# A change to a kernel

A Trainium2 kernel in Tile. Each change is traced through the code before it is run; then its result is given, and at the end why.

## The inputs

The reference program's inputs, by name, type and shape:

~~~text
x: float32 [8, 256, 256]
ctx_1024: float32 [8, 77, 256]
fside_Bx16xSxS2_0: float32 [8, 16, 256, 77]
fside_SxS2_0: float32 [256, 77]
mask_BxS2_bf0: bool [8, 77]
mask_BxS2_bk0: bool [8, 77]
L0_attn_W_in: float32 [1024, 256]
L0_attn_W_conv: float32 [512, 1, 4]
L0_attn_b_conv: float32 [512]
L0_attn_W_out: float32 [256, 512]
L0_attn_fA_log: float32 [512, 16]
L0_attn_fD: float32 [512]
L0_attn_fWx: float32 [96, 512]
L0_attn_fWdt: float32 [512, 64]
L0_attn_fbdt: float32 [512]
L0_attn_bA_log: float32 [512, 16]
L0_attn_bD: float32 [512]
L0_attn_bWx: float32 [96, 512]
L0_attn_bWdt: float32 [512, 64]
L0_attn_bbdt: float32 [512]
L0_xattn_ln_m_g: float32 [256]
L0_xattn_ln_m_b: float32 [256]
L0_xattn_ln_l_g: float32 [256]
L0_xattn_ln_l_b: float32 [256]
L0_xattn_Wq: float32 [256, 1024]
L0_xattn_Wkv: float32 [256, 2048]
L0_xattn_Wout: float32 [1024, 256]
L0_ffn_router_w: float32 [256, 8]
L0_ffn_router_b: float32 [8]
L0_ffn_sw1: float32 [256, 512]
L0_ffn_sb1: float32 [512]
L0_ffn_sw2: float32 [512, 256]
L0_ffn_sb2: float32 [256]
L0_ffn_rw1: float32 [8, 256, 512]
L0_ffn_rb1: float32 [8, 512]
L0_ffn_rw2: float32 [8, 512, 256]
L0_ffn_rb2: float32 [8, 256]
L1_attn_w_qkv: float32 [256, 768]
L1_attn_w_pre: float32 [16, 16]
L1_attn_w_post: float32 [16, 16]
L1_attn_w_out: float32 [256, 256]
L1_attn_b_out: float32 [256]
L1_xattn_Wq: float32 [256, 256]
L1_xattn_bq: float32 [256]
L1_xattn_Wk: float32 [256, 256]
L1_xattn_bk: float32 [256]
L1_xattn_Wv: float32 [256, 256]
L1_xattn_bv: float32 [256]
L1_xattn_Wo: float32 [256, 256]
L1_xattn_bo: float32 [256]
L1_ffn_Wq: float32 [4, 256, 256]
L1_ffn_bq: float32 [4, 256]
L1_ffn_Wk: float32 [4, 256, 256]
L1_ffn_bk: float32 [4, 256]
L1_ffn_Wv: float32 [4, 256, 256]
L1_ffn_bv: float32 [4, 256]
L1_ffn_Wg1: float32 [256, 128]
L1_ffn_bg1: float32 [128]
L1_ffn_Wg2: float32 [128, 4]
L1_ffn_bg2: float32 [4]
L1_ffn_Wo: float32 [256, 256]
L1_ffn_bo: float32 [256]
L2_attn_Wq: float32 [256, 256]
L2_attn_Wk: float32 [256, 256]
L2_attn_Wv: float32 [256, 256]
L2_attn_Wo: float32 [256, 256]
L2_xattn_ln_x_g: float32 [256]
L2_xattn_ln_x_b: float32 [256]
L2_xattn_ln_l_g: float32 [256]
L2_xattn_ln_l_b: float32 [256]
L2_xattn_q_gamma: float32 [64]
L2_xattn_k_gamma: float32 [64]
L2_xattn_W_q: float32 [256, 256]
L2_xattn_W_kv: float32 [256, 512]
L2_xattn_W_out: float32 [256, 256]
L2_xattn_b_out: float32 [256]
L2_ffn_k0: bool [512, 1024]
L2_ffn_k1: bool [1024, 1024]
L2_ffn_k2: bool [1024, 256]
L2_ffn_s0: float32 []
L2_ffn_s1: float32 []
L2_ffn_s2: float32 []
L3_attn_g1: float32 [256]
L3_attn_g2: float32 [256]
L3_attn_W_lin: float32 [256, 256]
L3_attn_b_lin: float32 [256]
L3_attn_W_conv: float32 [256, 256]
L3_attn_b_conv: float32 [256]
L3_attn_W_lin2: float32 [256, 256]
L3_attn_b_lin2: float32 [256]
L3_attn_Wa: float32 [256, 256]
L3_attn_ba: float32 [256]
L3_attn_Wx: float32 [256, 256]
L3_attn_bx: float32 [256]
L3_attn_Lam: float32 [256]
L3_attn_W1: float32 [256, 256]
L3_attn_b1: float32 [256]
L3_attn_W2: float32 [256, 256]
L3_attn_b2: float32 [256]
L3_attn_W3: float32 [256, 256]
L3_attn_b3: float32 [256]
L3_xattn_wq: float32 [256, 16, 64]
L3_xattn_wk: float32 [256, 16, 64]
L3_xattn_wv: float32 [256, 16, 64]
L3_xattn_wo: float32 [16, 64, 256]
L3_xattn_bo: float32 [256]
L3_ffn_w_up: float32 [1024, 256]
L3_ffn_w_down: float32 [256, 1024]
~~~

## The kernel

This version passes the check below. Parts that the changes do not touch are left out, as marked.

~~~python
from contextlib import ExitStack
import numpy as np
import concourse.bass as bass
import concourse.tile as tile
from concourse import mybir
F32 = mybir.dt.float32
U8 = mybir.dt.uint8
I32 = mybir.dt.int32
AF = mybir.ActivationFunctionType
ALU = mybir.AluOpType
AX = mybir.AxisListType
PSUM = bass.MemoryType.PSUM
DRAM = bass.MemoryType.DRAM
B, S, D = 8, 256, 256
C = 77
NB = 4
H = 16
BIG = 1e30
AHEAD = 4000
class Pack:
    def __init__(self):
        self.parts, self.at, self.n = [], {}, 0
    def add(self, name, a):
        a = np.asarray(a)
        shape = a.shape[1:]
        a = a.reshape(a.shape[0], -1)
        if a.shape[0] < 128:
            a = np.concatenate([a, np.zeros((128 - a.shape[0], a.shape[1]), a.dtype)], 0)
        self.at[name] = (self.n, shape)
        self.parts.append(a)
        self.n += a.shape[1]
    def mat(self, name, w):
        k, m = w.shape
        self.add(name, w.reshape(k // 128, 128, m).transpose(1, 0, 2))
    def col(self, name, v):
        self.add(name, v.reshape(-1, 128).T)
    def array(self):
        return np.ascontiguousarray(np.concatenate(self.parts, 1))
class View:
    def __init__(self, t, at):
        self.t, self.at = t, at
    def __getitem__(self, name):
        off, shape = self.at[name]
        n = int(np.prod(shape))
        v = self.t[:, off : off + n]
        if len(shape) == 2:
            v = v.rearrange("p (a b) -> p a b", a=shape[0])
        elif len(shape) == 3:
            v = v.rearrange("p (a b c) -> p a b c", a=shape[0], b=shape[1])
        return v
def constants():
# ... lines 52 to 71 left out
    k.add("row", p[:, None].astype(f))
    k.add("slots", np.broadcast_to(np.arange(32, dtype=f)[None, :], (128, 32)))
    k.add("slotrows", np.broadcast_to(np.arange(8, dtype=f)[None, :] * f(128), (128, 8)))
    for n in (8, 4):
# ... lines 76 to 78 left out
def apart(v, fill=0.0):
    w = np.zeros((*v.shape[:-1], H, 32), np.float32)
    w[..., :16] = v.reshape(*v.shape[:-1], H, 16)
    w[..., 16] = fill
    return w.reshape(*v.shape[:-1], H * 32)
def alibi():
    i, j = np.arange(128)[:, None], np.arange(128)[None, :]
    dist = np.concatenate([j - i, j + np.where(i < 64, 64, 128) - (i + 128)], 1)
    mask = np.where((dist <= 0) & (dist >= -64), 0, -BIG).astype(np.float32)
    slope = (2.0 ** (-(np.arange(H) + 1) * (8.0 / H))).astype(np.float32)
    return (dist.astype(np.float32)[:, None, :] * slope[None, :, None] + mask[:, None, :]).astype(np.float32)
def swap_halves(w):
    k, m = w.shape
    return w.reshape(k, m // 16, 2, 8)[:, :, ::-1, :].reshape(k, m)
def layout(a):
    arrays, at = {}, {}
    def put(name, pack):
        arrays[name], at[name] = pack.array(), pack.at
    def rows(name, *pairs):
        place, n = {}, 0
        for key, v in pairs:
            place[key] = (n, np.asarray(v).shape)
            n += np.asarray(v).size
        arrays[name] = np.concatenate([np.asarray(v).reshape(1, -1) for _, v in pairs], 1)
        at[name] = place
# ... lines 104 to 182 left out
    p.add("gq", np.tile(a[n + "q_gamma"], 2).reshape(128, 1))
    p.add("gk", np.tile(a[n + "k_gamma"], 2).reshape(128, 1))
# ... lines 185 to 211 left out
def pairs_of(t):
    return t.rearrange("p (b t) -> p b t", b=2)
class Base:
    def __init__(self, ctx, tc, d, at):
        self.tc, self.nc, self.d, self.at = tc, tc.nc, d, at
        nc = tc.nc
        const = ctx.enter_context(tc.tile_pool(name="const", bufs=1, side="left"))
        self.dram = ctx.enter_context(tc.tile_pool(name="dram", bufs=1, space=DRAM))
        n = d["consts"].shape[1]
        ct = const.tile([128, n], F32, name="consts")
        nc.sync.dma_start(ct, d["consts"])
        self.k = View(ct, at["consts"])
        self.neghalf = const.tile([128, 8], F32, name="neghalf")
# ... lines 225 to 227 left out
        for blk in range(NB):
            t = const.tile([128, 4, D], F32, name=f"x{blk}")
            nc.sync.dma_start(t, xd[:, 4 * blk : 4 * blk + 4, :])
            self.x.append(t)
class Net:
    def __init__(self, base, blks, side):
        self.base, self.blks, self.side = base, blks, side
        self.tc, self.nc, self.d, self.at = base.tc, base.nc, base.d, base.at
        self.k, self.neghalf = base.k, base.neghalf
        self.ident = self.k["ident"]
        self.turn = 0
    def scope(self, **psum):
        es = ExitStack()
        def pool(name, n, **kw):
            return es.enter_context(
                self.tc.tile_pool(name=f"{name}_{self.side}", bufs=n, side=self.side, reuse_waits="tile", **kw)
            )
        self.work = pool("work", 1)
        self.small = pool("small", 2)
        self.ps = {k: pool(k, n, space=PSUM) for k, n in psum.items()}
        return es
    def weights(self, i, split=1):
        src = self.d[f"w{i}"]
        n = src.shape[1]
        m = self.d[f"r{i}"].shape[1] if f"r{i}" in self.d and src.dtype != U8 else 0
        t = self.work.tile([128, n + m], src.dtype, name=f"w{i}")
        step = -(-n // split)
        for j in range(0, n, step):
            e = min(n, j + step)
            self.nc.sync.dma_start(t[:, j:e], src[:, j:e])
        w = View(t[:, :n], self.at[f"w{i}"])
        if not m:
            return w
        return w, self.row_biases(i, t[:, n : n + m])
    def row_biases(self, i, t):
        src = self.d[f"r{i}"]
        self.nc.sync.dma_start(t, src.to_broadcast([128, src.shape[1]]))
        return View(t, self.at[f"r{i}"])
    def context(self, kind, blk):
        t = self.work.tile([128, 2, 2 * C], F32, name="ctx_" + kind)
        self.nc.sync.dma_start(t, self.base.ctx[kind][:, :, 2 * blk * C : 2 * (blk + 1) * C])
        return t
    def bank(self, pool="mm"):
        return self.ps[pool].tile([128, 512], F32, name=pool, tag=pool)
    def copy(self, out, in_):
        self.turn = (self.turn + 1) % 3
        if self.turn:
            self.nc.scalar.copy(out, in_)
        else:
            self.nc.vector.tensor_copy(out, in_)
    def mms(self, out, pairs):
        pairs = list(pairs)
        for n, (lhs, rhs) in enumerate(pairs):
            self.nc.tensor.matmul(out, lhsT=lhs, rhs=rhs, start=n == 0, stop=n == len(pairs) - 1)
    def together(self, products):
        with self.tc.manual_schedule(engines={mybir.EngineType.PE}):
            for n, (out, lhs, rhs, start, stop, at) in enumerate(products):
                with self.tc.high_priority(offset=AHEAD) if n else ExitStack():
                    self.nc.tensor.matmul(out, lhsT=lhs, rhs=rhs, start=start, stop=stop, tile_position=at)
    def norm(self, srcs, out, rows=128):
        nc, n = self.nc, len(srcs)
        mv = self.small.tile([128, n, 2], F32, name="mv", tag=f"mv{n}")
        for i, s in enumerate(srcs):
            st = self.small.tile([128, 6], F32, name="st", tag="st")
            nc.vector.bn_stats(st[:rows], s)
            nc.vector.bn_aggr(mv[:rows, i, :], st[:rows])
        ve = self.small.tile([128, n], F32, name="ve", tag=f"ve{n}")
        nc.vector.tensor_scalar(ve[:rows], mv[:rows, :, 1], 1e-5, None, ALU.add)
        rs = self.small.tile([128, n], F32, name="rs", tag=f"rs{n}")
# ... lines 297 to 311 left out
                nc.vector.tensor_scalar(o, p, gain[:, kc : kc + 1], None, ALU.mult)
            else:
                nc.vector.tensor_scalar(o, p, gain[:, kc : kc + 1], bias[:, kc : kc + 1], ALU.mult, ALU.add)
    def x(self, blk, i):
        return self.base.x[blk][:, i, :]
    def normed(self, blk):
        xn = self.work.tile([128, 4, D], F32, name="xn")
        self.norm([self.x(blk, i) for i in range(4)], xn)
        return xn
    def normed_turned(self, blk, bufs=2):
        xn = self.normed(blk)
        xt = self.work.tile([128, 2, 512], F32, name="xt", bufs=bufs)
        self.turned(xn, [xt[:, kc, :] for kc in range(2)])
        return xt
    def add_rows(self, blk, bias):
        xs = self.base.x[blk]
        self.nc.gpsimd.tensor_tensor(xs, xs, bias.unsqueeze(1).to_broadcast([128, 4, D]), ALU.add)
    def add_product(self, blk, i, pairs):
        ps = self.bank()[:, :D]
        self.mms(ps, pairs)
        xs = self.x(blk, i)
        self.nc.vector.tensor_tensor(xs, ps, xs, ALU.add)
    def project(self, blk, b, ao, w):
        for i in range(2):
            self.add_product(
                blk, 2 * b + i, [(ao[:, c, i * 128 : i * 128 + 128], w[:, c, :]) for c in range(ao.shape[1])]
            )
    def reciprocal(self, v, n):
        r = self.small.tile([128, n], F32, name="rc", tag=f"rc{n}")
        self.nc.vector.reciprocal(r, v)
        return r
    def ranks(self, p, n, m, rank):
        nc = self.nc
        for i in range(n):
            mine = p[:, i, :].unsqueeze(2).to_broadcast([128, m, m])
            other = p[:, i, :].unsqueeze(1).to_broadcast([128, m, m])
            gt = self.small.tile([128, m, m], F32, name="gt", tag=f"gt{m}")
            eq = self.small.tile([128, m, m], F32, name="eq", tag=f"eq{m}")
            nc.vector.tensor_tensor(gt, other, mine, ALU.is_gt)
            nc.vector.tensor_tensor(eq, other, mine, ALU.is_equal)
            nc.vector.tensor_tensor(eq, eq, self.k[f"before{m}"].rearrange("p (a b) -> p a b", a=m), ALU.mult)
            nc.vector.tensor_tensor(gt, gt, eq, ALU.add)
            nc.vector.tensor_reduce(rank[:, i, :], gt, AX.X, ALU.add)
    def top2(self, p, n, m, of):
        rank = self.small.tile([128, n, m], F32, name="rank", tag=f"rank{m}")
        self.ranks(p, n, m, rank)
        w = self.small.tile([128, n, m], F32, name="top", tag=f"top{m}")
        self.nc.vector.scalar_tensor_tensor(w, rank, 1.5, of, ALU.is_lt, ALU.mult)
        return w
    def softmax_small(self, lg, n, m):
        nc = self.nc
        mx = self.small.tile([128, n], F32, name="smx", tag=f"smx{n}")
        nc.vector.tensor_reduce(mx, lg, AX.X, ALU.max)
        nc.vector.tensor_tensor(lg, lg, mx.unsqueeze(2).to_broadcast([128, n, m]), ALU.subtract)
        nc.scalar.activation(lg, lg, AF.Exp)
        sm = self.small.tile([128, n], F32, name="ssm", tag=f"ssm{n}")
        nc.vector.tensor_reduce(sm, lg, AX.X, ALU.add)
        r = self.reciprocal(sm, n)
        nc.vector.tensor_tensor(lg, lg, r.unsqueeze(2).to_broadcast([128, n, m]), ALU.mult)
def context(base):
    net = Net(base, range(NB), "left")
    nc = net.nc
    base.ctx = {kind: base.dram.tile([128, 2, B * C], F32, name="ctx_" + kind) for kind in ("raw", "nrm")}
    with net.scope(mm=4):
        rows = net.work.tile([C, B, D], F32, name="rows")
        nc.sync.dma_start(rows, net.d["ctx"].rearrange("b s c -> s b c"))
        z = net.work.tile([C, B, D], F32, name="z")
        net.norm([rows[:, b, :] for b in range(B)], z, rows=C)
        for src, kind in ((rows, "raw"), (z, "nrm")):
            dst = net.work.tile([128, 2, B * C], F32, name="turned_" + kind)
            for kc in range(2):
                for g in range(2):
                    ps = net.bank()
                    for j in range(4):
                        nc.tensor.transpose(
                            ps[:, j * C : j * C + C],
                            src[:, 4 * g + j, kc * 128 : kc * 128 + 128],
                            net.ident[:C, :C],
                        )
                    net.copy(dst[:, kc, g * 4 * C : (g + 1) * 4 * C], ps[:, : 4 * C])
            nc.sync.dma_start(base.ctx[kind], dst)
def ssm(net):
    nc = net.nc
    deep = 2 if net.side == "left" else 1
    with net.scope(mm=2, y=1):
        work = net.work
        w = net.weights(0, 3)
        neg_a, skip = {}, work.tile([128, 4], F32, name="skip")
        for d in "fb":
            e = work.tile([128, 4, 16], F32, name=f"nega_{d}")
            nc.scalar.activation(e, w[d + "A"], AF.Exp)
            nc.vector.tensor_scalar(e, e, -1.0, None, ALU.mult)
            neg_a[d] = e
        nc.vector.tensor_tensor(skip, w["fD"], w["bD"], ALU.add)
        for blk in net.blks:
            xt = net.normed_turned(blk, bufs=deep)
            u = work.tile([128, 4, 2, S], F32, name="u", bufs=deep)
            for c in range(4):
                ps = net.bank()
                net.mms(ps, [(w["W_in"][:, k, c * 128 : c * 128 + 128], xt[:, k, :]) for k in range(2)])
                u0 = work.tile([128, 2, 3 + S], F32, name="u0", bufs=2)
                nc.gpsimd.memset(u0[:, :, 0:3], 0.0)
                nc.scalar.copy(u0[:, :, 3:], pairs_of(ps))
                acc = work.tile([128, 2, S], F32, name="acc", bufs=2)
                nc.vector.tensor_scalar(
                    acc, u0[:, :, 0:S], w["conv"][:, c, 0:1], w["b_conv"][:, c : c + 1], ALU.mult, ALU.add
                )
                for k in range(1, 4):
                    nc.vector.scalar_tensor_tensor(
                        acc, u0[:, :, k : k + S], w["conv"][:, c, k : k + 1], acc, ALU.mult, ALU.add
                    )
                nc.scalar.activation(u[:, c], acc, AF.Silu)
                yield
            dbc, rows = {}, {}
            for d in "fb":
                ps = net.bank()
                net.mms(pairs_of(ps[:96]), [(w[d + "Wx"][:, c, :], u[:, c]) for c in range(4)])
                dbc[d] = work.tile([96, 512], F32, name="dbc_" + d, bufs=deep)
                nc.scalar.copy(dbc[d], ps[:96])
                rows[d] = net.base.dram.tile([32, 512], F32, name=f"rows{blk}{d}")
                nc.sync.dma_start(rows[d], dbc[d][64:96])
            yield
            for b in range(2):
                tok = slice(b * S, (b + 1) * S)
                y = [net.ps["y"].tile([128, 512], F32, name=f"y{c}") for c in range(2)]
                for d in "fb":
                    dl = work.tile([128, 4, S], F32, name="dl", bufs=2)
                    du = work.tile([128, 4, S], F32, name="du", bufs=2)
                    for c in range(0, 4, 2):
                        ps = net.bank()
                        for n in range(2):
                            cols = slice((c + n) * 128, (c + n) * 128 + 128)
                            net.mms(ps[:, n * S : (n + 1) * S], [(w[d + "Wdt"][:64, cols], dbc[d][:64, tok])])
                        nc.vector.tensor_tensor(
                            dl[:, c : c + 2, :],
                            pairs_of(ps),
                            w[d + "bdt"][:, c : c + 2].unsqueeze(2).to_broadcast([128, 2, S]),
                            ALU.add,
                        )
                    nc.vector.scalar_tensor_tensor(du, dl, -1.0, dl, ALU.mult, ALU.min)
                    nc.scalar.activation(du, du, AF.Exp)
                    nc.scalar.activation(du, du, AF.Ln, bias=1.0)
                    nc.vector.scalar_tensor_tensor(dl, dl, 0.0, du, ALU.max, ALU.add)
                    nc.gpsimd.tensor_tensor(du, dl, u[:, :, b], ALU.mult)
                    first = 0 if d == "f" else S - 1
                    nc.vector.memset(dl[:, :, first : first + 1], BIG)
                    order = slice(None) if d == "f" else slice(None, None, -1)
                    by_state = rows[d].rearrange("(k n) t -> n k t", k=2)
                    yield
                    for n in range(16):
                        if n % 2 == 0:
                            bc = work.tile([128, 2, 2, S], F32, name="rep", bufs=1 + deep)
                            for m in range(2):
                                nc.sync.dma_start(
                                    bc[:, m], by_state[n + m : n + m + 1, :, tok].to_broadcast([128, 2, S])
                                )
                        for c in range(2):
                            st = net.bank()
                            for m in range(2):
                                nc.scalar.activation(
                                    st[:, m * S : (m + 1) * S],
                                    dl[:, 2 * c + m, :],
                                    AF.Exp,
                                    scale=neg_a[d][:, 2 * c + m, n : n + 1],
                                )
                            both = [128, 2, S]
                            db = work.tile([128, 512], F32, name="db", bufs=3)
                            nc.gpsimd.tensor_tensor(
                                pairs_of(db),
                                du[:, 2 * c : 2 * c + 2, :],
                                bc[:, n % 2, 0, :].unsqueeze(1).to_broadcast(both),
                                ALU.mult,
                            )
                            nc.vector.tensor_tensor_scan(
                                st[:, order], st[:, order], db[:, order], 0.0, ALU.mult, ALU.add
                            )
                            hc = work.tile([128, 512], F32, name="hc", bufs=3)
                            nc.vector.tensor_tensor(
                                pairs_of(hc),
                                pairs_of(st),
                                bc[:, n % 2, 1, :].unsqueeze(1).to_broadcast(both),
                                ALU.mult,
                            )
                            nc.tensor.matmul(
                                y[c],
                                lhsT=net.ident,
                                rhs=hc,
                                start=d == "f" and n == 0,
                                stop=d == "b" and n == 15,
                            )
                            yield
                g = work.tile([128, 4, S], F32, name="g")
                for c in range(4):
                    nc.vector.scalar_tensor_tensor(
                        g[:, c, :],
                        u[:, c, b],
                        skip[:, c : c + 1],
                        y[c // 2][:, c % 2 * S : (c % 2 + 1) * S],
                        ALU.mult,
                        ALU.add,
                    )
                for c in range(0, 4, 2):
                    ps = net.bank()
                    for n in range(2):
                        cols = slice(512 + (c + n) * 128, 640 + (c + n) * 128)
                        net.mms(ps[:, n * S : (n + 1) * S], [(w["W_in"][:, k, cols], xt[:, k, tok]) for k in range(2)])
                    res = work.tile([128, 2, S], F32, name="res", bufs=deep)
                    nc.scalar.activation(res, pairs_of(ps), AF.Silu)
                    nc.vector.scalar_tensor_tensor(
                        g[:, c : c + 2, :], res, 0.5, g[:, c : c + 2, :], ALU.mult, ALU.mult
                    )
                net.project(blk, b, g, w["W_out"])
                yield
def joined(net, blk, w, names):
    nc = net.nc
    gm, bm, gl, bl = (w[k] for k in names)
    ctx = net.context("nrm", blk)
    xn = net.normed(blk)
    net.norm([xn[:, i, :] for i in range(4)], xn)
    kv = net.work.tile([128, 2, 2, C + S], F32, name="kv")
    net.turned(xn, [kv[:, kc, :, C:] for kc in range(2)], gl, bl)
    for kc in range(2):
        nc.vector.tensor_scalar(
            kv[:, kc, :, :C],
            ctx[:, kc, :].rearrange("p (b t) -> p b t", b=2),
            gm[:, kc : kc + 1],
            bm[:, kc : kc + 1],
            ALU.mult,
            ALU.add,
        )
    return kv
NK = C + S
CH = NK // 3
def perceive(net, c, q, k, v, mask, av):
    nc = net.nc
    pv = net.work.tile([CH, 2, 3, S], F32, name="pv", bufs=2)
    for i in range(2):
        sc = net.ps["sc"].tile([128, 2, 512], F32, name="sc")
        net.together(
            (
                sc[:, e, :NK],
                q[64 * e : 64 * e + 64, i * 128 : i * 128 + 128],
                k[64 * e : 64 * e + 64, :],
                True,
                True,
                (64 * e, 0),
            )
            for e in (1, 0)
        )
        if mask is not None:
            nc.vector.tensor_tensor(
                sc[:, :, :C], sc[:, :, :C], mask.unsqueeze(1).to_broadcast([128, 2, C]), ALU.add
            )
        nm = net.small.tile([128, 2], F32, name="pnm", tag="pnm", bufs=3)
        nc.vector.tensor_reduce(nm, sc[:, :, :NK], AX.X, ALU.max, negate=True)
        sm = net.small.tile([128, 2], F32, name="psm", tag="psm", bufs=3)
        ex = net.work.tile([128, 2, NK], F32, name="pex", bufs=2)
        for e in range(2):
            nc.scalar.activation(
                ex[:, e, :], sc[:, e, :NK], AF.Exp, bias=nm[:, e : e + 1], accum_out=sm[:, e : e + 1]
            )
        r = net.small.tile([128, 2], F32, name="prc", tag="prc", bufs=3)
        nc.vector.reciprocal(r, sm)
        for e in range(2):
            nc.vector.tensor_scalar(ex[:, e, :], ex[:, e, :], r[:, e : e + 1], None, ALU.mult)
        for e in range(2):
            pt = net.bank()
            for j in range(3):
                nc.tensor.transpose(pt[:CH, j * 128 : j * 128 + 128], ex[:, e, j * CH : (j + 1) * CH], net.ident)
            net.copy(pv[:, e, :, i * 128 : i * 128 + 128], pt[:CH, :384].rearrange("p (j t) -> p j t", j=3))
    net.together(
        (av[64 * e : 64 * e + 64, :], v[:, j, e * 64 : e * 64 + 64], pv[:, e, j, :], j == 0, j == 2, (0, 64 * e))
        for j in range(3)
        for e in (1, 0)
    )
def perceiver16(net):
    nc = net.nc
    with net.scope(mm=1, sc=1, av=1):
        w = net.weights(1, 4)
        for blk in net.blks:
            kv = joined(net, blk, w, ("ln_m_g", "ln_m_b", "ln_l_g", "ln_l_b"))
            yield
            for b in range(2):
                v = net.work.tile([CH, 3, 1024], F32, name="v")
                for n in range(2):
                    for j in range(3):
                        ps = net.bank()
                        net.mms(
                            ps[:CH],
                            [
                                (
                                    kv[:, kc, b, j * CH : (j + 1) * CH],
                                    w["Wkv"][:, kc, 1024 + n * 512 : 1536 + n * 512],
                                )
                                for kc in range(2)
                            ],
                        )
                        net.copy(v[:, j, n * 512 : n * 512 + 512], ps[:CH])
                        yield
                ao = net.work.tile([128, 8, S], F32, name="ao")
                for c in range(8):
                    cs = slice(c * 128, c * 128 + 128)
                    q = net.work.tile([128, S], F32, name="q", bufs=3)
                    k = net.work.tile([128, NK], F32, name="k", bufs=3)
                    ps = net.bank()[:, :S]
                    net.mms(ps, [(w["Wq"][:, kc, cs], kv[:, kc, b, C:]) for kc in range(2)])
                    nc.scalar.mul(q, ps, 0.125)
                    ps = net.bank()[:, :NK]
                    net.mms(ps, [(w["Wkv"][:, kc, cs], kv[:, kc, b, :]) for kc in range(2)])
                    net.copy(k, ps)
                    yield
                    if c % 2 == 0:
                        av = net.bank("av")
                    perceive(net, c, q, k, v[:, :, cs], None, pairs_of(av)[:, c % 2])
                    if c % 2 == 1:
                        net.copy(ao[:, c - 1 : c + 1, :], pairs_of(av))
                    yield
                net.project(blk, b, ao, w["Wo"])
                yield
def moe(net):
    nc = net.nc
    nt = 4 * len(net.blks)
    ns = 2 * nt + 7
    with net.scope(mm=2, o=2):
        es = net.work
        w, r = net.weights(2)
        table, results = net.base.slots[net.side]
        zero = es.tile([128, D], F32, name="zero")
        nc.gpsimd.memset(zero, 0.0)
        nc.sync.dma_start(
            table.rearrange("(s p) c -> p s c", p=128), zero.unsqueeze(1).to_broadcast([128, ns, D])
        )
        ones = es.tile([128, 128], F32, name="ones")
        nc.gpsimd.memset(ones, 1.0)
        probs = es.tile([128, nt, 8], F32, name="probs")
        rank = es.tile([128, nt, 8], F32, name="rank")
        top = es.tile([128, nt, 8], F32, name="top")
        xns, xts = [], []
        for n, blk in enumerate(net.blks):
            xn = es.tile([128, 4, D], F32, name="xn", bufs=len(net.blks))
            net.norm([net.x(blk, i) for i in range(4)], xn)
            xt = es.tile([128, 2, 512], F32, name="xt", bufs=len(net.blks))
            net.turned(xn, [xt[:, kc, :] for kc in range(2)])
            xns.append(xn)
            xts.append(xt)
            ps = net.bank()
            for i in range(4):
                net.mms(
                    ps[:, i * 8 : i * 8 + 8],
                    [(xt[:, kc, i * 128 : i * 128 + 128], w["router"][:, kc, :]) for kc in range(2)],
                )
            p = probs[:, 4 * n : 4 * n + 4, :]
            nc.vector.tensor_tensor(
                p,
                ps[:, :32].rearrange("p (i e) -> p i e", i=4),
                r["router_b"].unsqueeze(1).to_broadcast([128, 4, 8]),
                ALU.add,
            )
            net.softmax_small(p, 4, 8)
            net.ranks(p, 4, 8, rank[:, 4 * n : 4 * n + 4, :])
            net.add_rows(blk, r["sb2"])
            yield
        nc.vector.scalar_tensor_tensor(top, rank, 1.5, probs, ALU.is_lt, ALU.mult)
        rows, gate, which = places(net, nt, ns, ones, rank, probs)
        spread = []
        for t in range(nt):
            for k in range(2):
                spread.append(
                    nc.gpsimd.indirect_dma_start(
                        table,
                        bass.IndirectOffsetOnAxis(ap=rows[:, k, t : t + 1], axis=0),
                        xns[t // 4][:, t % 4, :],
                        None,
                    )
                )
        apart_from_each_other(net, spread)
        yield
        def shared(n):
            blk, xt = net.blks[n], xts[n]
            h = es.tile([128, 4, 512], F32, name="h")
            for c in range(4):
                ps = net.bank()
                net.mms(ps, [(w["sw1"][:, kc, c * 128 : c * 128 + 128], xt[:, kc, :]) for kc in range(2)])
                nc.scalar.activation(h[:, c, :], ps, AF.Gelu, bias=w["sb1"][:, c : c + 1])
                yield
            for i in range(4):
                pairs = [(h[:, c, i * 128 : i * 128 + 128], w["sw2"][:, c, :]) for c in range(4)]
                o = net.bank("o")
                nc.tensor.transpose(o[:8, 256:384], top[:, 4 * n + i, :], net.ident)
                tw = es.tile([8, 128], F32, name="tw", bufs=2)
                nc.vector.tensor_copy(tw, o[:8, 256:384])
                pairs.append((tw, w["rb2"][:8, :]))
                net.mms(o[:, :D], pairs)
                xs = net.x(blk, i)
                nc.vector.tensor_tensor(xs, o[:, :D], xs, ALU.add)
                yield
        for n in range(len(net.blks)):
            yield from shared(n)
        for s in range(ns):
            we = es.tile([128, 2052], F32, name="we", bufs=3)
            nc.gpsimd.indirect_dma_start(
                we, None, net.d["experts"], bass.IndirectOffsetOnAxis(ap=which[:, s : s + 1], axis=0)
            )
            w1 = we[:, :1024].rearrange("p (k m) -> p k m", k=2)
            w2 = we[:, 1024:2048].rearrange("p (k m) -> p k m", k=4)
            xs = es.tile([128, D], F32, name="xs", bufs=3)
            read_after(net, nc.sync.dma_start(xs, table[s * 128 : s * 128 + 128, :]), spread)
            ps = net.bank()
            for kc in range(2):
                nc.tensor.transpose(ps[:, kc * 128 : kc * 128 + 128], xs[:, kc * 128 : kc * 128 + 128], net.ident)
            xt = es.tile([128, 2, 128], F32, name="xst", bufs=2)
            nc.vector.tensor_copy(xt, ps[:, :256].rearrange("p (k t) -> p k t", k=2))
            ps = net.bank()
            h = es.tile([128, 4, 128], F32, name="hs", bufs=2)
            for c in range(4):
                cols = slice(c * 128, c * 128 + 128)
                net.mms(ps[:, cols], [(w1[:, kc, cols], xt[:, kc, :]) for kc in range(2)])
            for c in range(4):
                nc.scalar.activation(
                    h[:, c, :], ps[:, c * 128 : c * 128 + 128], AF.Gelu, bias=we[:, 2048 + c : 2049 + c]
                )
            yield
            o = net.bank("o")[:, :D]
            net.mms(o, [(h[:, c, :], w2[:, c, :]) for c in range(4)])
            ys = es.tile([128, D], F32, name="ys", bufs=2)
            net.copy(ys, o)
            nc.sync.dma_start(results[s * 128 : s * 128 + 128, :], ys)
            yield
        for t in range(nt):
            xs = net.x(net.blks[t // 4], t % 4)
            for k in range(2):
                got = es.tile([128, D], F32, name="got", bufs=4)
                nc.gpsimd.indirect_dma_start(
                    got, None, results, bass.IndirectOffsetOnAxis(ap=rows[:, k, t : t + 1], axis=0)
                )
                nc.vector.scalar_tensor_tensor(xs, got, gate[:, k, t : t + 1], xs, ALU.mult, ALU.add)
            yield
def places(net, nt, ns, ones, rank, probs):
    nc, es, k = net.nc, net.work, net.k
    sel = es.tile([128, 2, nt, 8], F32, name="sel")
    for n in range(2):
        nc.vector.tensor_scalar(sel[:, n], rank, float(n), None, ALU.is_equal)
    cum = es.tile([128, nt + 1, 8], F32, name="cum")
    nc.vector.memset(cum[:, 0, :], 0.0)
    for t in range(nt):
        nc.vector.scalar_tensor_tensor(cum[:, t + 1, :], rank[:, t, :], 1.5, cum[:, t, :], ALU.is_lt, ALU.add)
    mine = es.tile([128, nt, 8], F32, name="mine")
    nc.vector.tensor_scalar(mine, rank, 1.5, None, ALU.is_lt)
    ps = net.bank()
    flat = lambda v: v.rearrange("p t e -> p (t e)")
    net.mms(ps[:, : nt * 8], [(k["ahead"], flat(mine)), (ones, flat(cum[:, :nt, :]))])
    net.mms(ps[:, nt * 8 : nt * 8 + 8], [(ones, cum[:, nt, :])])
    cube = [128, 8, 8]
    t = es.tile(cube, F32, name="cube")
    count = es.tile([128, 3, 8], F32, name="count")
# ... lines 767 to 781 left out
    pos = es.tile([128, nt, 8], F32, name="pos")
# ... lines 783 to 790 left out
    gate = es.tile([128, 2, nt], F32, name="gate")
    at = es.tile([128, 2, nt], F32, name="at")
    rows = es.tile([128, 2, nt], I32, name="rows")
    each = es.tile([128, 2, nt, 8], F32, name="each")
# ... lines 795 to 798 left out
    nc.vector.tensor_tensor(count[:, 2, :], count[:, 2, :], count[:, 1, :], ALU.add)
    wide = [128, ns, 8]
    past = es.tile(wide, F32, name="past")
    nc.vector.tensor_tensor(
        past,
        k["slots"][:, :ns].unsqueeze(2).to_broadcast(wide),
        count[:, 2, :].unsqueeze(1).to_broadcast(wide),
        ALU.is_ge,
    )
    expert = es.tile([128, ns], F32, name="expert")
# ... lines 809 to 811 left out
    which = es.tile([128, ns], I32, name="which")
    nc.vector.tensor_copy(which, expert)
    return rows, gate, which
def apart_from_each_other(net, writes):
    key = f"spread_{net.side}"
    for ins in writes:
        net.tc.add_to_no_dep_group(key, ins.ins)
        net.tc.declare_no_dep(ins.ins, group=key, reason="rows of their own")
def read_after(net, read, writes):
    for ins in writes:
        net.tc.add_manual_dep(
            read.ins,
            ins.ins.name,
            mybir.DependencyInfo(mybir.DependencyClass.Sync, mybir.DependencyReason.DATA),
            reason="written by it",
        )
def roped(net, xt, w, rot, c0, out):
    nc = net.nc
    both = [128, 2, S]
    for c in range(2):
        cols = slice(c0 + c * 128, c0 + c * 128 + 128)
        t = out[:, c, :]
        s = net.work.tile([128, 512], F32, name="rope_s", bufs=2)
# ... lines 835 to 841 left out
def talking(net):
    nc = net.nc
    with net.scope(mm=1, sc=1, pt=1, o=1):
        work = net.work
        w, r = net.weights(3, 2)
        for blk in net.blks:
# ... lines 848 to 850 left out
            q = work.tile([128, 2, 512], F32, name="q", bufs=2)
            k = work.tile([128, 2, 512], F32, name="k", bufs=2)
# ... lines 853 to 856 left out
            v = work.tile([128, 4, D], F32, name="v", bufs=2)
# ... lines 858 to 862 left out
            for b in range(2):
                tok = slice(b * S, (b + 1) * S)
                o = net.bank("o")
                for h in range(H):
                    qs = work.tile([128, 2, S], F32, name="qs", bufs=2)
# ... lines 868 to 877 left out
                    nm = net.small.tile([128, 2], F32, name="nm", tag="nm", bufs=3)
                    nc.vector.tensor_reduce(nm, pairs_of(sc), AX.X, ALU.max, negate=True)
                    ex = work.tile([128, 2, S], F32, name="ex", bufs=2)
                    sm = net.small.tile([128, 2], F32, name="sm", tag="sm", bufs=3)
# ... lines 882 to 889 left out
                    rc = net.small.tile([128, 2], F32, name="rc", tag="rc", bufs=3)
# ... lines 891 to 893 left out
                    vh = work.tile([128, 2, D], F32, name="vh", bufs=2)
# ... lines 895 to 907 left out
                    pv = work.tile([128, 2, S], F32, name="pv", bufs=2)
# ... lines 909 to 920 left out
                ao = work.tile([128, 2, S], F32, name="ao", bufs=2)
# ... lines 922 to 924 left out
def by_parity(net, out, ps, bias, scale):
    for e in range(2):
        net.nc.vector.tensor_scalar(out[e], ps, bias, scale[:, e : e + 1], ALU.add, ALU.mult)
def flags(net, name):
    nc = net.nc
    raw = net.work.tile([128, B * C], U8, name=name + "_raw")
    nc.sync.dma_start(raw, net.d[name].to_broadcast([128, B * C]))
    m = net.work.tile([128, B, C], F32, name=name)
    nc.vector.tensor_copy(m.rearrange("p b c -> p (b c)"), raw)
    return m
def one_parity(t, e):
    return t.rearrange("p (h e d) -> p h e d", e=2, d=16)[:, :, e, :]
def zeroed(net, shape, name, n=2):
    ts = [net.work.tile(shape, F32, name=f"{name}{i}") for i in range(n)]
    for t in ts:
        net.nc.gpsimd.memset(t, 0.0)
    return ts
def biased(net):
    nc = net.nc
    with net.scope(mm=1, sc=2, av=1):
        work = net.work
# ... lines 946 to 949 left out
        for blk in net.blks:
            ctx = net.context("raw", blk)
            kt = work.tile([128, 2, 2 * C], F32, name="kt", bufs=2)
# ... lines 953 to 959 left out
            q = work.tile([128, 2, 2, 512], F32, name="q")
# ... lines 961 to 965 left out
            for b in range(2):
# ... lines 967 to 974 left out
                bias = work.tile([128, 2, C], F32, name="bias", bufs=2)
# ... lines 976 to 978 left out
                pv = [work.tile([C, 8, S], F32, name="pv", bufs=2) for c in range(2)]
                for i in range(2):
                    s = work.tile([128, 16, C], F32, name="s", bufs=2)
# ... lines 982 to 1026 left out
                ao = work.tile([128, 2, S], F32, name="ao", bufs=2)
# ... lines 1028 to 1030 left out
def softmax_heads(net, s):
    nc = net.nc
    every = [128, 16, C]
    mx = net.small.tile([128, 16], F32, name="mx16", tag="mx16")
    nc.vector.tensor_reduce(mx, s, AX.X, ALU.max)
    nc.gpsimd.tensor_tensor(s, s, mx.unsqueeze(2).to_broadcast(every), ALU.subtract)
    nc.scalar.activation(s, s, AF.Exp)
    sm = net.small.tile([128, 16], F32, name="sm16", tag="sm16")
    nc.vector.tensor_reduce(sm, s, AX.X, ALU.add)
    rc = net.reciprocal(sm, 16)
    nc.gpsimd.tensor_tensor(s, s, rc.unsqueeze(2).to_broadcast(every), ALU.mult)
def turned_heads(net, s, outs):
    for g in range(4):
        pt = net.bank()
        for j in range(4):
            net.nc.tensor.transpose(pt[:C, j * 128 : j * 128 + 128], s[:, 4 * g + j, :], net.ident)
        n = g % 2 * 4
        net.copy(outs[g // 2][:, n : n + 4, :], pt[:C, :].rearrange("p (h t) -> p h t", h=4))
def routed(net):
    nc = net.nc
    with net.scope(mm=1, sc=2, av=1):
        work = net.work
# ... lines 1053 to 1057 left out
        for blk in net.blks:
# ... lines 1059 to 1061 left out
            pool = net.small.tile([128, 2, 2], F32, name="pooled", tag="pooled")
# ... lines 1063 to 1067 left out
            g1 = net.small.tile([128, 2], F32, name="g1", tag="g1")
# ... lines 1069 to 1072 left out
            lg = net.small.tile([128, 2, 4], F32, name="lg", tag="lg")
# ... lines 1074 to 1079 left out
            ones = net.small.tile([128, 2, 4], F32, name="gex", tag="gex")
            mx = net.small.tile([128, 2], F32, name="gmx", tag="gmx")
# ... lines 1082 to 1085 left out
            sm = net.small.tile([128, 2], F32, name="gsm", tag="gsm")
# ... lines 1087 to 1090 left out
            for b in range(2):
                tok = slice(b * S, (b + 1) * S)
                mix = {}
                for name in ("Wk", "Wq", "Wv", "bq", "bk", "bv"):
# ... lines 1095 to 1099 left out
                    else:
                        o = m = work.tile([128, part.shape[2]], F32, name="m_" + name)
                        parts = [part[:, e, :] for e in range(4)]
                    if name in ("Wv", "bv"):
                        nc.gpsimd.tensor_scalar(o, parts[0], gw[:, b, 0:1], None, ALU.mult)
                        for e in range(1, 4):
                            t = work.tile([128, part.shape[2]], F32, name="m_part")
# ... lines 1107 to 1115 left out
                q = work.tile([128, 4, S], F32, name="q")
                k = work.tile([128, 4, S], F32, name="k")
# ... lines 1118 to 1180 left out
                turned = work.tile([128, 4, S], F32, name="avt", bufs=2)
                for c in range(0, 4, 2):
                    av = net.bank("av")
                    for n in range(2):
                        pv = []
                        for g0 in range(0, 4, 2):
# ... lines 1187 to 1202 left out
                            for g in range(2):
                                t = work.tile([128, 2, S], F32, name="pv", bufs=6)
# ... lines 1205 to 1228 left out
def normalized(net, t):
# ... lines 1230 to 1235 left out
    rc = net.small.tile([128, 32], F32, name="rc32", tag="rc32")
    nc.vector.reciprocal(rc, ps[:, :32])
    wide = net.work.tile([128, 32, 32], F32, name="rcw")
# ... lines 1239 to 1249 left out
def windowed(net):
    nc = net.nc
    G = S // 64
    with net.scope(mm=1, sc=2, av=1):
        work = net.work
        w = net.weights(6, 2)
        bias = work.tile([128, H, S], F32, name="alibi")
        nc.sync.dma_start(bias, net.d["alibi"].rearrange("p (h s) -> p h s", h=H))
        v = zeroed(net, [128, 3, 2, D], "v", 1)[0]
        for blk in net.blks:
            xt = net.normed_turned(blk, bufs=1)
            yield
            q = work.tile([128, 2, 512], F32, name="q")
            k = work.tile([128, 2, 512], F32, name="k")
# ... lines 1264 to 1266 left out
            qp = work.tile([128, 2, 2, 512], F32, name="qp")
# ... lines 1268 to 1270 left out
            for b in range(2):
# ... lines 1272 to 1278 left out
                kg = work.tile([128, 2, H, G], F32, name="kg")
                xg = work.tile([128, 2, H, G], F32, name="xg")
# ... lines 1281 to 1291 left out
                vg = work.tile([H * G, D], F32, name="vg")
# ... lines 1293 to 1295 left out
                for c in range(2):
                    pv = []
                    parts = ((0, 128, 0, 0), (128, 64, 64, 0), (192, 64, 128, 64))
                    for hf in range(2):
# ... lines 1300 to 1316 left out
                        ex = work.tile([128, 4, 2, 128], F32, name="ex", bufs=2)
# ... lines 1318 to 1323 left out
                        nm = net.small.tile([128, 4, 2], F32, name="wnm", tag="wnm")
                        nc.vector.tensor_reduce(nm, ex, AX.X, ALU.max, negate=True)
                        sm = net.small.tile([128, 4, 2], F32, name="wsm", tag="wsm")
# ... lines 1327 to 1335 left out
                        rc = net.small.tile([128, 4, 2], F32, name="wrc", tag="wrc")
# ... lines 1337 to 1339 left out
                        for n in range(0, 4, 2):
# ... lines 1341 to 1345 left out
                            t = work.tile([128, 2, S], F32, name="pv", bufs=5)
# ... lines 1347 to 1366 left out
                ao = work.tile([128, 2, S], F32, name="ao", bufs=2)
                net.copy(ao, pairs_of(av))
                pgt = work.tile([H * G, S], F32, name="pgt")
                for i in range(2):
# ... lines 1371 to 1373 left out
                    pg = work.tile([128, H, G], F32, name="pg", bufs=2)
# ... lines 1375 to 1386 left out
def head_norm(net, ps, out, gain):
    nc = net.nc
    n = ps.shape[1]
    raw = net.work.tile([128, NK], F32, name="hn_raw", bufs=2)
    sq = net.work.tile([128, NK], F32, name="hn_sq", bufs=2)
# ... lines 1392 to 1399 left out
def perceiver4(net):
    nc = net.nc
    with net.scope(mm=1, sc=1, av=1):
        work = net.work
# ... lines 1404 to 1406 left out
        gq = net.small.tile([128, 1], F32, name="gq", tag="gq")
        nc.vector.tensor_scalar(gq, w["gq"], 0.125, None, ALU.mult)
        for blk in net.blks:
# ... lines 1410 to 1412 left out
            for b in range(2):
                q = work.tile([128, 2, S], F32, name="q", bufs=2)
                k = work.tile([128, 2, NK], F32, name="k", bufs=2)
# ... lines 1416 to 1424 left out
                v = work.tile([CH, 3, D], F32, name="v", bufs=2)
# ... lines 1426 to 1430 left out
                ao = work.tile([128, 2, S], F32, name="ao", bufs=2)
# ... lines 1432 to 1439 left out
def signs(net):
    nc = net.nc
    with net.scope(mm=3, o=1):
        work = net.work
        r = net.row_biases(8, net.small.tile([128, 3], F32, name="r8", tag="r8"))
        sc = net.small.tile([128, 3], F32, name="scales", tag="scales")
# ... lines 1446 to 1448 left out
        w0 = work.tile([128, 2, 1024], F32, name="sw0")
        w1 = work.tile([128, 8, 1024], F32, name="sw1")
        w2 = work.tile([128, 8, D], F32, name="sw2")
# ... lines 1452 to 1458 left out
        for blk in net.blks:
            xt = net.normed_turned(blk, bufs=1)
            yield
            for b in range(2):
                h0 = work.tile([128, 8, S], F32, name="h0")
                h1 = work.tile([128, 8, S], F32, name="h1")
# ... lines 1465 to 1480 left out
def row_rms(net, src, out, least, eps):
    nc = net.nc
    ss = net.small.tile([128, 4], F32, name="rss", tag="rss")
    junk = net.work.tile([128, D], F32, name="rjunk")
    for i in range(4):
        nc.scalar.activation(junk, src[:, i, :], AF.Square, accum_out=ss[:, i : i + 1])
    inverse_rms(net, ss, D, least, eps)
    for i in range(4):
        nc.vector.tensor_scalar(out[:, i, :], src[:, i, :], ss[:, i : i + 1], None, ALU.mult)
def inverse_rms(net, ss, n, least, eps):
    nc = net.nc
    half = net.small.tile([128, 4], F32, name="rhalf", tag="rhalf")
    nc.vector.tensor_scalar(half, net.neghalf[:, :4], -1.0, None, ALU.mult)
    nc.vector.tensor_scalar(ss, ss, 1.0 / n, None, ALU.mult)
    nc.gpsimd.tensor_tensor(ss, ss, half, ALU.pow)
    nc.vector.tensor_scalar(ss, ss, least, eps, ALU.max, ALU.add)
    nc.vector.reciprocal(ss, ss)
def recurrent(net):
    nc = net.nc
    with net.scope(mm=3, o=1):
        work = net.work
        w, r = net.weights(9, 2)
        la = net.small.tile([128, 2], F32, name="la", tag="la")
        t = net.small.tile([128, 2], F32, name="lat", tag="lat")
# ... lines 1505 to 1510 left out
        def dense(name, bias, src, out, func=None):
            for c in range(2):
                ps = net.bank()
                net.mms(ps, [(w[name][:, kc, c * 128 : c * 128 + 128], src[:, kc, :]) for kc in range(2)])
                if func is None:
                    nc.vector.tensor_scalar(out[:, c, :], ps, w[bias][:, c : c + 1], None, ALU.add)
                else:
                    nc.scalar.activation(out[:, c, :], ps, func, bias=w[bias][:, c : c + 1])
        def fresh(name, bufs=1):
            return work.tile([128, 2, 512], F32, name=name, bufs=bufs)
        for blk in net.blks:
            y0 = net.normed(blk)
            xn = work.tile([128, 4, D], F32, name="xr")
            row_rms(net, y0, xn, 1e-12 / 16, 0.0)
            xt = work.tile([128, 2, 512], F32, name="xt")
# ... lines 1526 to 1552 left out
            res = work.tile([128, 4, D], F32, name="res")
# ... lines 1554 to 1559 left out
            xn = work.tile([128, 4, D], F32, name="xr")
            row_rms(net, res, xn, 1e-12 / 16, 0.0)
            xs = net.base.x[blk]
            nc.gpsimd.tensor_tensor(xs, xs, res, ALU.add)
            net.add_rows(blk, r["b3"])
            xm = work.tile([128, 2, 512], F32, name="xt")
# ... lines 1566 to 1579 left out
def crossed(net):
    nc = net.nc
    with net.scope(mm=1, sc=1, av=1):
        work = net.work
        w, r = net.weights(10, 4)
        for blk in net.blks:
            ctx = net.context("raw", blk)
            kt = work.tile([128, 8, 2 * C], F32, name="kt")
# ... lines 1588 to 1595 left out
            for b in range(2):
                tok = slice(b * S, (b + 1) * S)
                v = work.tile([C, 1024], F32, name="v")
# ... lines 1599 to 1606 left out
                ao = work.tile([128, 8, S], F32, name="ao")
                for hf in range(2):
                    q = work.tile([128, 4, S], F32, name="q", bufs=2)
# ... lines 1610 to 1616 left out
                    pv = work.tile([C, 8, S], F32, name="pv", bufs=2)
                    for i in range(2):
                        every = [128, 8, C]
                        s = work.tile(every, F32, name="s", bufs=2)
                        sc = net.ps["sc"].tile([128, 2, 512], F32, name="sc")
# ... lines 1622 to 1634 left out
                        mx = net.small.tile([128, 2, 4], F32, name="mx8", tag="mx8", bufs=3)
# ... lines 1636 to 1643 left out
                        sm = net.small.tile([128, 8], F32, name="sm8", tag="sm8", bufs=3)
# ... lines 1645 to 1679 left out
def ternary(net):
    nc = net.nc
    with net.scope(mm=3, o=1):
        work = net.work
        w = net.weights(11, 2)
        ones = work.tile([128, 128], F32, name="ones")
        nc.gpsimd.memset(ones, 1.0)
        quant = []
        for name in ("up", "down"):
# ... lines 1689 to 1691 left out
            s = net.small.tile([128, 1], F32, name="tsum", tag="tsum")
# ... lines 1693 to 1695 left out
            th = net.small.tile([128, 2], F32, name="thr", tag="thr")
            nc.vector.tensor_scalar(th[:, 0:1], ps, 1.0 / (128 * n), 0.5, ALU.mult, ALU.mult)
            nc.vector.tensor_scalar(th[:, 1:2], th[:, 0:1], -1.0, None, ALU.mult)
            low = work.tile([128, n], F32, name="low")
            wt = work.tile([128, n], F32, name="q_" + name)
# ... lines 1701 to 1707 left out
        for blk in net.blks:
            y0 = net.normed(blk)
            xn = work.tile([128, 4, D], F32, name="xr")
            row_rms(net, y0, xn, 0.0, 1e-8)
            xt = work.tile([128, 2, 512], F32, name="xt")
            net.turned(xn, [xt[:, kc, :] for kc in range(2)])
            yield
            h = work.tile([128, 8, 512], F32, name="h")
            sums = net.bank("o")
            for c in range(8):
# ... lines 1718 to 1720 left out
                sq = work.tile([128, 512], F32, name="sq", bufs=2)
# ... lines 1722 to 1732 left out
            ss = net.small.tile([128, 4], F32, name="hss", tag="hss")
# ... lines 1734 to 1741 left out
LAYERS = (ssm, perceiver16, moe, talking, biased, routed, windowed, perceiver4, signs, recurrent, crossed, ternary)
SHARE = (620, 300, 150, 300, 80, 140, 140, 120, 170, 110, 160, 100)
def steps_of(layer, blks):
    per = {
        ssm: 1 * (4 + 1 + 2 * (2 * (1 + 32) + 1)),
# ... lines 1747 to 1757 left out
    }
    return per[layer] * len(blks)
def thread(base, blks, side, run, speed):
    net, t = Net(base, blks, side), 0.0
    for n in run:
        layer = LAYERS[n]
        dt = SHARE[n] / speed / steps_of(layer, blks)
        for _ in layer(net):
            t += dt
            yield t
def build(tc, d, at, out, run=range(12)):
    with ExitStack() as ctx:
        base = Base(ctx, tc, d, at)
        context(base)
        base.slots = {
            side: [base.dram.tile([23 * 128, D], F32, name=f"{name}_{side}") for name in ("slots", "results")]
            for side in ("left", "right")
        }
        lag = 1.01 * SHARE[run[0]]
        total = sum(SHARE[n] for n in run)
        threads = [
            [0.0, 0, thread(base, (0, 1), "left", run, 1.0)],
            [lag, 1, thread(base, (2, 3), "right", run, total / max(total - lag, 1.0))],
        ]
        while threads:
# ... lines 1783 to 1790 left out
        for blk in range(NB):
            tc.nc.sync.dma_start(od[:, 4 * blk : 4 * blk + 4, :], base.x[blk])
def kernel(**inputs):
    import concourse.bacc as _bacc
# ... lines 1795 to 1797 left out
    d = {
        k: nc.dram_tensor(f"in_{k}", v.shape, mybir.dt.from_np(v.dtype), kind="ExternalInput").ap()
        for k, v in arrays.items()
    }
    out = nc.dram_tensor("out", (B, S, D), F32, kind="ExternalOutput").ap()
# ... lines 1803 to 1807 left out
~~~

## The check

Each version is built for the chip and then run in the instruction-level simulator with its race detector on. The run must end, and the outputs must be finite and agree with the reference within bounds. A version can fail by a data race, a semaphore race, a deadlock, NaN or inf, wrong values, a read of memory that it has not written, or a refusal by the build. The simulator fills memory that was never written with NaN and refuses most reads of bytes that still belong to an earlier tile. Tile gives a tile its slot at its first write; tiles of one tag take their slots in the order in which the code first writes them, while other ready work may be reordered; a deadlock over slots is found when the kernel is built.

## Change 1, to the kernel above

~~~diff
--- before.py
+++ after.py
@@ -430,6 +430,14 @@
                 nc.scalar.copy(dbc[d], ps[:96])
                 rows[d] = net.base.dram.tile([32, 512], F32, name=f"rows{blk}{d}")
                 nc.sync.dma_start(rows[d], dbc[d][64:96])
+            if blk == net.blks[0]:
+                table = net.base.slots[net.side][0]
+                ns = table.shape[0] // 128
+                zero = work.tile([128, D], F32, name="zero")
+                nc.gpsimd.memset(zero, 0.0)
+                nc.sync.dma_start(
+                    table.rearrange("(s p) c -> p s c", p=128), zero.unsqueeze(1).to_broadcast([128, ns, D])
+                )
             yield
             for b in range(2):
                 tok = slice(b * S, (b + 1) * S)
@@ -636,11 +644,6 @@
         es = net.work
         w, r = net.weights(2)
         table, results = net.base.slots[net.side]
-        zero = es.tile([128, D], F32, name="zero")
-        nc.gpsimd.memset(zero, 0.0)
-        nc.sync.dma_start(
-            table.rearrange("(s p) c -> p s c", p=128), zero.unsqueeze(1).to_broadcast([128, ns, D])
-        )
         ones = es.tile([128, 128], F32, name="ones")
         nc.gpsimd.memset(ones, 1.0)
         probs = es.tile([128, nt, 8], F32, name="probs")
~~~

### Trace

1. The diff, hunk by hunk.
 - Hunk 1, in `ssm`: after the two `rows[d]` stores and before the `yield`, on the thread's first block only, it adds the names `table` and `ns`, a work tile `zero` [128, 256] F32 (1024 B per partition, bufs 1), a GpSimd memset, and one sync-queue DMA into all of `slots_<side>` in DRAM.
 - Hunk 2, in `moe`: the same tile, memset and DMA are removed. `table`, `results`, `ns` and `ones` stay.
 - No PSUM bank and no hand-written semaphore is touched.

2. Names and shapes. Does `net.base.slots` exist when `ssm` reaches the new line? `build` assigns it after `context(base)` and before the list `threads` is made. The `thread` bodies are generators, so nothing of `ssm` runs earlier. Entry `[0]` is "slots", the one `moe` unpacks as `table`; `[1]` is "results". The table has 23 * 128 = 2944 rows, so `ns` = 23. In `moe`, `nt = 4 * 2 = 8` and `ns = 2 * 8 + 7 = 23`. The two agree, so every row that `moe` reads is covered. The names `table`, `ns` and `zero` collide with nothing printed in `ssm`, whose body is fully printed; `n` and `d` are not rebound by the insertion.

3. How often it runs. Left has blks (0, 1): `blk == net.blks[0]` holds for 0 and not for 1. Right has (2, 3): it holds for 2 and not for 3. Each side writes its own table once. `zero` is allocated once in each `ssm` scope, so its single slot is never contested and cannot form a slot cycle.

4. Operands. The memset writes fp32 to an SBUF tile from GpSimd, which is allowed. The DMA destination is `"(s p) c -> p s c"`, giving [128, 23, 256] on the DRAM side; the source is the SBUF tile with partitions in dim 0 and a zero step in the middle. The Trainium skill lets a DMA source repeat but warns against a destination naming an element twice; here row s*128+p is named once for each (p, s). Its warning about SBUF patterns that step partitions in later dims does not apply, since the partition stays in dim 0. Each run is 1024 B, with 128*23 = 2944 runs over 16 engines, 184 each, far under the 65,535 limit.

5. Neighbours on the engines. In the order written, the GpSimd memset follows block 0's `u0` border memsets and precedes the `du` products. It touches only `zero`. On sync, the DMA is written after the `rows[d]` stores and before the `bc` loads. It waits for the memset, which waits for nothing from this block, so no cycle arises: the sync queue may stall for a short memset, never on something behind itself. On that queue, issue is not completion: could the `bc` loads read `rows[d]` early? Their dependency is on the `rows[d]` writes themselves and Tile gives them their own wait; the new DMA touches other DRAM bytes.

6. Release of `zero`. The `ssm` scope closes when the layer ends, and later tiles on that side may take its bytes (`perceiver16` next). Can an overwrite meet a DMA still reading `zero`? Tile generates a release that depends on all accessors of a tile, the DMA included, and the pool is made with `reuse_waits="tile"`. The next tile on those bytes therefore waits for that DMA's completion. Closed by the tile's own release.

7. Order of the zero fill and the scatters, the place with the most at stake. The scatters in `moe` are `nc.gpsimd.indirect_dma_start(table, ...)`, 2 * 8 = 16 of them. The Trainium skill says two DMAs are unordered unless the issuer of the second waits for the first one's completion semaphore. Who provides that wait now? `table` is a tile of `base.dram`, whose pool outlives every layer, so its access history carries from `ssm` to `moe` although the Python scope differs. The write-after-write edge from fill to scatter belongs to the tile, not to the place of the call. `apart_from_each_other` puts only the members of `spread` in the no-dependency group; the fill is in no group before or after, so nothing waives its edge.
 First scatter, t=0, k=0: it waits for the fill. Middle, t=4: even if only the first scatter had carried the edge, that wait is on the GpSimd queue ahead of this one's issue, if the queue keeps that order. Last, t=7, k=1: likewise. No edge has gone with the removed block, since the removed DMA is the one that moved.

8. Reads of the table. For s = 0, 11 and 22, `xs` loads rows s*128 to s*128+127, each with `read_after(..., spread)`, thus after all 16 scatters. Rows that no scatter hits hold zero from the fill; the load overlaps the fill's bytes and the tracker orders it after the fill too. Could anything write `table` between `ssm` and `moe`? The printed lines use `base.slots` only in `moe` and here. The left-out parts of layers 3 and up follow `moe` on the same side, and `perceiver16` between them is fully printed and does not touch it. The other side has its own table. So unfilled rows are still zero, and no NaN can come from them.

9. Was the order of layers assumed? `run=range(12)` puts layer 0, `ssm`, before layer 2, `moe`, on each side. A run that skipped layer 0 would leave the table unwritten; the default does not. The lines of `kernel` that call `build` are partly left out.

10. `zero` in `moe`: is it read later? `moe` is fully printed and mentions no other use; `places` does not receive it. Its removal leaves no dangling name.

11. Space. `ssm` grows by 1 KiB, `moe` shrinks by 1 KiB. With lag 1.01 * 620 = 626, right `ssm` runs beside left `perceiver16`, `moe` and perhaps the start of `talking`. The largest printed pair: right `ssm` work is about 92,400 B, taking `w0` as about 20,100 B from the operand shapes, plus 1,024 = 93,424. Left `perceiver16` is about 88,700 B. With x at 16,384 B that is about 198,500 B, against roughly 208 KiB = 212,992 usable. About 14 KB remains for the constants and small tiles, whose widths are partly left out; the printed constants are a few hundred floats. `talking` is partly left out, so its total cannot be formed. Left `ssm` with deep = 2 is about 113 KiB and the right side has not begun, so it is safe.

12. Pacing. No `yield` is added or removed, so the counts `steps_of` assumes are unchanged; its printed `ssm` figure per block is 4+1+2*(2*33+1) = 139, and the yields in `ssm` still give that.

13. Weighing. No fault was found. The riskiest new access is the fill of `table`, issued two layers earlier than the scatters that overwrite it; the dependency on the long-lived tile `table`, which the no-dependency group over `spread` alone does not waive, closes it. What remains is a small doubt over SBUF space with unseen constants. The forecast is a pass.

Verdict before the run: it passes the check (chance of passing: 90 in 100).

### Result

The version passed the check. It also gave the right result on a Trainium2 chip.

## Why change 1 passed

A near version produced NaN or inf:

~~~text
NonfiniteError: slots_left_178 has 26368 nan elements, 80.46875%
~~~

From that version to this one:

~~~diff
--- before.py
+++ after.py
@@ -431,4 +431,12 @@
                 rows[d] = net.base.dram.tile([32, 512], F32, name=f"rows{blk}{d}")
                 nc.sync.dma_start(rows[d], dbc[d][64:96])
+            if blk == net.blks[0]:
+                table = net.base.slots[net.side][0]
+                ns = table.shape[0] // 128
+                zero = work.tile([128, D], F32, name="zero")
+                nc.gpsimd.memset(zero, 0.0)
+                nc.sync.dma_start(
+                    table.rearrange("(s p) c -> p s c", p=128), zero.unsqueeze(1).to_broadcast([128, ns, D])
+                )
             yield
             for b in range(2):
~~~

The deciding rule comes from the code and the check: every byte that `moe` reads from `table` must have been written first. Each expert slot loads `table[s * 128 : s * 128 + 128, :]`, 128 whole rows, while the scatters fill only the rows that tokens were given. Padding rows therefore need the zero fill.

The added `dma_start` writes all 23 * 128 = 2944 rows in `ssm`, under `if blk == net.blks[0]`, once per side. `moe` computes the same 23 from `2 * 8 + 7`.

The move could most easily have broken at the scatters, which must land after the fill. `table` is a tile of the long-lived `base.dram` pool, so Tile still tracks the write-after-write, and `apart_from_each_other(net, spread)` puts only the 16 scatters in the no-dependency group, not the fill. `read_after` puts every load after them.

The near version lacks exactly these lines, and its `moe` has no fill either. Its message reports 26368 NaN elements, 80.46875%. That makes 32768 = 128 * 256 elements, one slot load, with 26368 / 256 = 103 rows' worth of NaN and 25 rows' worth written. The message names the buffer `slots_left_178`, not the instruction; the read is likely the `xs` load. The near version on a chip: not run.

The trace in hindsight. The forecast was right. Step 8 decided it, with step 2: rows that no scatter hits hold zero only through the fill, and 23 agrees on both sides. Step 7 supplied the order of fill and scatters. Recounts agree: 2944 rows, 184 runs per engine, 139 yields, and about 198,500 B for right `ssm` beside left `perceiver16`. Step 9 rested on left-out lines of `kernel`, and step 11 on unseen constants and an unformed total for `talking`. The pass settles that the build fits and that layer 0 precedes `moe` in the checked run. Runs that skip layer 0: not run.

To carry over. When an initial fill of a DRAM scatter buffer moves to an earlier layer, check that it still covers every row later read whole, runs once for each buffer before the scatters, is in no no-dependency group, and keeps its tracked order with them.
